# A change to a kernel

A Trainium2 kernel in Tile. Each change is traced through the code before it is run; then its result is given, and at the end why.

## The inputs

The reference program's inputs, by name, type and shape:

~~~text
x: float32 [4, 512, 256]
ctx_768: float32 [4, 64, 192]
L0_xattn_Wq: float32 [256, 256]
L0_xattn_bq: float32 [256]
L0_xattn_Wk: float32 [192, 256]
L0_xattn_bk: float32 [256]
L0_xattn_Wv: float32 [192, 256]
L0_xattn_bv: float32 [256]
L0_xattn_Wo: float32 [256, 256]
L0_xattn_bo: float32 [256]
L0_xattn_ln_g: float32 [256]
L0_xattn_ln_b: float32 [256]
L0_xattn_W1: float32 [256, 1024]
L0_xattn_b1: float32 [1024]
L0_xattn_W2: float32 [1024, 256]
L0_xattn_b2: float32 [256]
L1_xattn_Wq1: float32 [256, 1024]
L1_xattn_Wk1: float32 [256, 1024]
L1_xattn_Wv1: float32 [256, 1024]
L1_xattn_Wo1: float32 [1024, 256]
L1_xattn_bo1: float32 [256]
L1_xattn_Wq2: float32 [256, 1024]
L1_xattn_Wk2: float32 [192, 1024]
L1_xattn_Wv2: float32 [192, 1024]
L1_xattn_Wo2: float32 [1024, 256]
L1_xattn_bo2: float32 [256]
L1_xattn_Wp: float32 [256, 2048]
L1_xattn_bp: float32 [2048]
L1_xattn_Wf: float32 [1024, 256]
L1_xattn_bf: float32 [256]
L1_xattn_g1: float32 [256]
L1_xattn_b1: float32 [256]
L1_xattn_g2: float32 [256]
L1_xattn_b2: float32 [256]
L1_xattn_g3: float32 [256]
L1_xattn_b3: float32 [256]
L2_xattn_pre_w1: float32 [192, 256]
L2_xattn_pre_w2: float32 [256, 256]
L2_xattn_norm_w: float32 [4, 256]
L2_xattn_in_proj_w: float32 [4, 1024, 256]
L2_xattn_conv_w: float32 [4, 512, 4]
L2_xattn_conv_b: float32 [4, 512]
L2_xattn_x_proj_w: float32 [4, 48, 512]
L2_xattn_dt_proj_w: float32 [4, 512, 16]
L2_xattn_dt_proj_b: float32 [4, 512]
L2_xattn_A_log: float32 [4, 512, 16]
L2_xattn_D_param: float32 [4, 512]
L2_xattn_out_proj_w: float32 [4, 256, 512]
L2_xattn_final_norm_w: float32 [256]
L3_xattn_ln1_g: float32 [256]
L3_xattn_ln1_b: float32 [256]
L3_xattn_ln2_g: float32 [256]
L3_xattn_ln2_b: float32 [256]
L3_xattn_ln3_g: float32 [256]
L3_xattn_ln3_b: float32 [256]
L3_xattn_sa_wq: float32 [256, 256]
L3_xattn_sa_bq: float32 [256]
L3_xattn_sa_wk: float32 [256, 256]
L3_xattn_sa_bk: float32 [256]
L3_xattn_sa_wv: float32 [256, 256]
L3_xattn_sa_bv: float32 [256]
L3_xattn_sa_wo: float32 [256, 256]
L3_xattn_sa_bo: float32 [256]
L3_xattn_ca_wq: float32 [256, 256]
L3_xattn_ca_bq: float32 [256]
L3_xattn_ca_wk: float32 [256, 192]
L3_xattn_ca_bk: float32 [256]
L3_xattn_ca_wv: float32 [256, 192]
L3_xattn_ca_bv: float32 [256]
L3_xattn_ca_wo: float32 [256, 256]
L3_xattn_ca_bo: float32 [256]
L3_xattn_mlp_w1: float32 [1024, 256]
L3_xattn_mlp_b1: float32 [1024]
L3_xattn_mlp_w2: float32 [256, 1024]
L3_xattn_mlp_b2: float32 [256]
~~~

## The kernel

This version passes the check below. Parts that the changes do not touch are left out, as marked.

~~~python
from contextlib import ExitStack
import concourse.bass as bass
import concourse.tile as tile
from concourse import mybir
from concourse.masks import make_identity
from concourse._compat import with_exitstack
F32 = mybir.dt.float32
AF = mybir.ActivationFunctionType
ALU = mybir.AluOpType
AX = mybir.AxisListType
PSUM = bass.MemoryType.PSUM
DRAM = bass.MemoryType.DRAM
P = 128
B = 4
T = 512
NT = B * T // P
TPB = T // P
D = 256
DC = D // P
S = 64
CP = 96
H = 16
FF = 1024
L = 4
E = 512
EC = E // P
NS = 16
R = 16
TS = S + T
TH = TS // 2
NR = TS // CP
EPS = 1e-5
_COLS = [
# ... lines 34 to 41 left out
_COL = {}
# ... lines 43 to 46 left out
NCOL = _n
_ROWS = ["l0_bv", "l0_bo", "l0_b2", "l1_bo1", "l1_bo2", "l1_bf", "l2_fw", "l3_bv", "l3_bo", "l3_cbv", "l3_cbo", "l3_mb2"]
_ROW = {name: i for i, name in enumerate(_ROWS)}
def on_gpsimd(i):
    return i % 4 == 3
@with_exitstack
def kernel_body(ctx: ExitStack, tc: tile.TileContext, t: dict, out: bass.AP):
    nc = tc.nc
    keep = ctx.enter_context(tc.tile_pool(name="keep", bufs=1))
    ident = keep.tile([P, P], F32, name="ident")
    make_identity(nc, ident)
    cols = keep.tile([P, NCOL], F32, name="cols")
    nc.scalar.dma_start(out=cols, in_=t["cols"])
    ctxT = keep.tile([CP, 2, B, 2, S], F32, name="ctxT")
    nc.scalar.dma_start(out=ctxT, in_=t["ctxT"].rearrange("(c p) b r s -> p c b r s", p=CP))
    mean_w = keep.tile([P, 1], F32, name="mean_w")
    nc.gpsimd.memset(mean_w, 1.0 / D)
    def col(name, i=0, n=1):
        at = _COL[name][0] + i
        return cols[:, at : at + n]
    def row(pool, name):
        r = pool.tile([P, D], F32, name=f"row_{name}")
        nc.scalar.dma_start(out=r, in_=t["rows"][_ROW[name]].partition_broadcast(P))
        return r
    def load_w(pool, name, shape, p=P, src=None, **kw):
        w = pool.tile(shape, F32, name=f"w_{name}", **kw)
        nc.sync.dma_start(out=w, in_=(t[name] if src is None else src).rearrange("(c p) n -> p c n", p=p))
        return w
    turn = [0]
    def affine(dst, src, mul=None, add=None):
        turn[0] += 1
        if turn[0] % 2:
# ... lines 79 to 90 left out
    def matmul_k(dst, pairs):
        n = len(pairs)
        for i, (a, b) in enumerate(pairs):
            nc.tensor.matmul(dst, a, b, start=(i == 0), stop=(i == n - 1))
    def ln_stats(pool, src):
        mv = pool.tile([P, NT, 2], F32, name="ln_mv", tag="ln_mv")
        for i in range(NT):
            st = pool.tile([P, 6], F32, name="ln_st", tag="ln_st", bufs=4)
            nc.vector.bn_stats(out=st, in_=src[:, i, :])
            nc.vector.bn_aggr(out=mv[:, i, :], in_=st)
        rstd = pool.tile([P, NT], F32, name="ln_rstd", tag="ln_rstd")
        nc.vector.tensor_scalar(rstd, mv[:, :, 1], EPS, None, ALU.add)
        nc.scalar.activation(rstd, rstd, AF.Sqrt)
        nc.vector.reciprocal(rstd, rstd)
        return mv, rstd
    def transposed(pool, psum, src, name, g=None, bb=None):
        dst = pool.tile([P, DC, T], F32, name=name, tag=name, bufs=2)
        for c in range(DC):
            ps = psum.tile([P, T], F32, name="ps_tr", tag="pt")
            for j in range(TPB):
                nc.tensor.transpose(ps[:, j * P : (j + 1) * P], src[:, j, c * P : (c + 1) * P], ident)
            affine(dst[:, c, :], ps, None if g is None else col(g, c), None if bb is None else col(bb, c))
        return dst
    def ln_T(pool, psum, src, stats, b, g, bb):
        mv, rstd = stats
        xn = pool.tile([P, TPB, D], F32, name="xn", tag="xn")
        for j in range(TPB):
            i = b * TPB + j
            nc.vector.tensor_scalar(
                xn[:, j, :], src[:, i, :], mv[:, i, 0:1], rstd[:, i : i + 1], ALU.subtract, ALU.mult
            )
        return transposed(pool, psum, xn, "hT", g, bb)
    def out_proj(psum, AT, Wo, n, j, add, dst):
        po = psum.tile([P, T], F32, name="ps_wo", tag="o")
        matmul_k(po[:, :D], [(AT[:, c, j * P : (j + 1) * P], Wo[:, c, :]) for c in range(n)])
        nc.vector.tensor_add(dst, po[:, :D], add)
    def cross_kv(pool, psum, Wk, Wv, hd, bk=None, bv=None):
        nch = H * hd // P
        hpc = P // hd
        Kbd = pool.tile([P, nch, B, hpc, S], F32, name="Kbd")
        Vbd = pool.tile([P, B, H // 2, 2, hd], F32, name="Vbd")
        nc.gpsimd.memset(Vbd, 0.0)
        if hd == 64:
            nc.gpsimd.memset(Kbd, 0.0)
        for m in range(nch):
            ps = psum.tile([P, T], F32, name="ps_k", tag="pt")
            matmul_k(
                ps[:, : B * S],
                [(Wk[:, c, m * P : (m + 1) * P], ctxT[:, c, :, 0, :]) for c in range(2)],
            )
            psb = ps[:, : B * S].rearrange("p (b s) -> p b s", b=B)
            if hd == 64:
                for j in range(2):
                    q = slice(j * 64, (j + 1) * 64)
                    nc.vector.tensor_copy(Kbd[q, m, :, j, :], psb[q])
            else:
                kT = pool.tile([P, B, S], F32, name="kT_c", tag="kT_c", bufs=2)
                nc.vector.tensor_scalar(kT, psb, col(bk, m), None, ALU.add)
                nc.vector.tensor_mul(
                    Kbd[:, m],
                    kT.unsqueeze(2).broadcast_to([P, B, hpc, S]),
                    col("mask", 0, 8).unsqueeze(1).unsqueeze(3).broadcast_to([P, B, hpc, S]),
                )
        for b in range(B):
            ps = psum.tile([P, 2, T], F32, name="ps_v", tag="big")
            w = H * hd
            for n0 in range(0, w, T):
                n1 = min(w, n0 + T)
                matmul_k(
                    ps[:, n0 // T, : n1 - n0],
                    [(ctxT[:, c, b].rearrange("p r s -> p (r s)"), Wv[:, c, n0:n1]) for c in range(2)],
                )
            psv = ps.rearrange("p a n -> p (a n)")[:, :w].rearrange("p (h r d) -> p h r d", r=2, d=hd)
            for r in range(2):
                q = slice(r * 64, (r + 1) * 64)
                if bv is None:
                    nc.scalar.copy(Vbd[q, b, :, r, :], psv[q, :, r, :])
                else:
                    bvv = bv.rearrange("p (h r d) -> p h r d", r=2, d=hd)
                    nc.vector.tensor_add(Vbd[q, b, :, r, :], psv[q, :, r, :], bvv[q, :, r, :])
        return Kbd, Vbd
    def cross_group(pool, psum, qT, j0, b, Kbd, Vbd, hd, Wo, add, dst):
        nch = H * hd // P
        w = (P // hd) * S
        pT = pool.tile([P, H // 2, 2, P], F32, name="pT", tag="pT", bufs=2)
        for jj in range(2):
            j = j0 + jj
            ps = psum.tile([P, 2, T], F32, name="ps_s", tag="big")
# ... lines 179 to 188 left out
            nm = pool.tile([P, H], F32, name="nm", tag="nm", bufs=3)
            nc.vector.tensor_reduce(nm, sc, AX.X, ALU.max, negate=True)
            pr = pool.tile([P, H, S], F32, name="pr", tag="pr", bufs=2)
            nc.vector.tensor_add(pr, sc, nm.unsqueeze(2).broadcast_to([P, H, S]))
            nc.scalar.activation(pr, pr, AF.Exp)
            rs = pool.tile([P, H], F32, name="rs", tag="rs", bufs=3)
# ... lines 195 to 198 left out
            for g in range(2):
                pp = psum.tile([P, 4, P], F32, name="ps_pt", tag="pt")
# ... lines 201 to 204 left out
        AT = pool.tile([P, nch, 2 * P], F32, name="AT", tag="AT", bufs=2)
        ppc = P // (2 * hd)
        for m in range(nch):
            po = psum.tile([P, T], F32, name="ps_o", tag="o")
            for k in range(ppc):
                nc.tensor.matmul(
                    po[k * 2 * hd : (k + 1) * 2 * hd, : 2 * P],
                    Vbd[:, b, m * ppc + k].rearrange("p r d -> p (r d)"),
                    pT[:, m * ppc + k].rearrange("p j n -> p (j n)"),
                    start=True,
                    stop=True,
                )
            affine(AT[:, m, :], po[:, : 2 * P])
        for jj in range(2):
            i = b * TPB + j0 + jj
            out_proj(psum, AT, Wo, nch, jj, add(i), dst(i))
    def self_group(pool, psum, b, qT, kT, V, hd, stride, Wo, x_res):
        hpc = P // stride
        AT = pool.tile([P, 4, T], F32, name="AT", tag="AT")
        for m in range(4):
            pTs = [pool.tile([P, TPB, T], F32, name="pT", tag="pT", bufs=hpc + 1) for _ in range(hpc)]
            for i in range(TPB):
                for j0 in range(0, hpc, 2):
                    ps = psum.tile([P, 2, T], F32, name="ps_s", tag="big")
                    for j in range(2):
                        q = slice((j0 + j) * stride, (j0 + j) * stride + hd)
                        nc.tensor.matmul(
                            ps[:, j, :], qT[q, m, i * P : (i + 1) * P], kT[q, m, :], start=True, stop=True
                        )
                    nm = pool.tile([P, 2], F32, name="nm", tag="nm", bufs=4)
                    nc.vector.tensor_reduce(nm, ps, AX.X, ALU.max, negate=True)
                    pr = pool.tile([P, 2, T], F32, name="pr", tag="pr", bufs=3)
                    rs = pool.tile([P, 2], F32, name="rs", tag="rs", bufs=4)
                    for j in range(2):
                        nc.scalar.activation(
                            pr[:, j, :], ps[:, j, :], AF.Exp, bias=nm[:, j : j + 1], accum_out=rs[:, j : j + 1]
                        )
                    nc.vector.reciprocal(rs, rs)
                    for j in range(2):
                        nc.vector.tensor_scalar(pr[:, j, :], pr[:, j, :], rs[:, j : j + 1], None, ALU.mult)
                    for j in range(2):
                        pp = psum.tile([P, TPB, P], F32, name="ps_pt", tag="pt")
                        for c in range(TPB):
                            nc.tensor.transpose(pp[:, c, :], pr[:, j, c * P : (c + 1) * P], ident)
                        affine(pTs[j0 + j][:, :, i * P : (i + 1) * P], pp)
            po = psum.tile([P, T], F32, name="ps_o", tag="o")
            for c in range(TPB):
                for j in range(hpc):
                    h = m * hpc + j
                    nc.tensor.matmul(
                        po[j * stride : (j + 1) * stride, :],
                        V[:, c, h * stride : (h + 1) * stride],
                        pTs[j][:, c, :],
                        start=(c == 0),
                        stop=(c == TPB - 1),
                    )
            affine(AT[:, m, :], po)
        for j in range(TPB):
            x = x_res[:, b * TPB + j, :]
            out_proj(psum, AT, Wo, 4, j, x, x)
    def project_T(psum, dst, W, hT, scale=None, bias=None, m0=0):
        for m in range(0, dst.shape[1], 2):
            ps = psum.tile([P, 2, T], F32, name="ps_q", tag="big")
            for k in range(2):
                at = (m0 + m + k) * P
                matmul_k(ps[:, k, :], [(W[:, c, at : at + P], hT[:, c, :]) for c in range(DC)])
            if bias is None:
                affine(dst[:, m : m + 2, :], ps, scale)
            else:
                for k in range(2):
                    b_col = col(bias, m0 + m + k)
                    if scale is None:
                        nc.vector.tensor_scalar(dst[:, m + k, :], ps[:, k, :], b_col, None, ALU.add)
                    else:
                        nc.vector.tensor_scalar(dst[:, m + k, :], ps[:, k, :], b_col, scale, ALU.add, ALU.mult)
    def ffn(pool, psum, hT, W1, b1, W2, b, x_res, store=None):
        gT = pool.tile([P, FF // P, T], F32, name="gT", tag="gT", bufs=2)
        for f in range(0, FF // P, 2):
            ps = psum.tile([P, 2, T], F32, name="ps_f", tag="big")
            for k in range(2):
                at = (f + k) * P
                matmul_k(ps[:, k, :], [(W1[:, c, at : at + P], hT[:, c, :]) for c in range(DC)])
                nc.scalar.activation(gT[:, f + k, :], ps[:, k, :], AF.Gelu, bias=col(b1, f + k))
        ffn_out(psum, gT, W2, b, x_res, store)
    def ffn_out(psum, gT, W2, b, x_res, store=None):
        for j in range(TPB):
            po = psum.tile([P, T], F32, name="ps_w2", tag="o")
            matmul_k(
                po[:, :D], [(gT[:, f, j * P : (j + 1) * P], W2[:, f, :]) for f in range(FF // P)]
            )
            x = x_res[:, b * TPB + j, :]
            nc.vector.tensor_add(x, po[:, :D], x)
            if store is not None:
                store(b * TPB + j, x)
    def add_bias(x_res, bias, i):
        nc.gpsimd.tensor_add(x_res[:, i, :], x_res[:, i, :], bias)
    def layer0(X, psum):
        with ExitStack() as st:
            wp = st.enter_context(tc.tile_pool(name="w0", bufs=1))
# ... lines 304 to 315 left out
            keep0 = st.enter_context(tc.tile_pool(name="k0", bufs=1))
            out0 = keep0.tile([P, NT, D], F32, name="out0")
            with tc.tile_pool(name="a0", bufs=1) as pool:
                Kbd, Vbd = cross_kv(pool, psum, Wk, Wv, 16, "l0_bk", bv)
                for b in range(B):
                    xT = transposed(pool, psum, X[:, b * TPB : (b + 1) * TPB, :], "xT")
                    qT = pool.tile([P, DC, T], F32, name="qT", tag="qT", bufs=2)
# ... lines 323 to 327 left out
            with tc.tile_pool(name="f0", bufs=1) as pool:
# ... lines 329 to 335 left out
    def layer1(X, psum, wp, w):
        with ExitStack() as st:
            pool = st.enter_context(tc.tile_pool(name="a1s", bufs=1))
            bo1 = row(pool, "l1_bo1")
            stats = ln_stats(pool, X)
            for b in range(B):
# ... lines 342 to 344 left out
                for g in range(2):
                    qT = pool.tile([P, 4, T], F32, name="qT", tag="qT", bufs=2)
                    kT = pool.tile([P, 4, T], F32, name="kT", tag="kT", bufs=2)
                    V = pool.tile([P, TPB, T], F32, name="V", tag="V", bufs=2)
                    project_T(psum, qT, w["Wq1"], hT, 0.125, m0=4 * g)
                    project_T(psum, kT, w["Wk1"], hT, m0=4 * g)
                    for j in range(0, TPB, 2):
                        ps = psum.tile([P, 2, T], F32, name="ps_v", tag="big")
# ... lines 353 to 363 left out
        with ExitStack() as st:
            pool = st.enter_context(tc.tile_pool(name="a1c", bufs=1))
# ... lines 366 to 370 left out
            for b in range(B):
# ... lines 372 to 374 left out
                qT = pool.tile([P, 8, T], F32, name="qT", tag="qT")
# ... lines 376 to 382 left out
        with ExitStack() as st:
            pool = st.enter_context(tc.tile_pool(name="a1f", bufs=1))
            bf = row(pool, "l1_bf")
            stats = ln_stats(pool, X)
            for b in range(B):
# ... lines 388 to 390 left out
                gT = pool.tile([P, FF // P, T], F32, name="gT", tag="gT", bufs=2)
                for f in range(FF // P):
                    at = f * P
                    ps = psum.tile([P, 2, T], F32, name="ps_f", tag="big")
                    for k, n in ((1, "Wpg"), (0, "Wpa")):
                        matmul_k(ps[:, k, :], [(w[n][:, c, at : at + P], hT[:, c, :]) for c in range(DC)])
                    ge = pool.tile([P, T], F32, name="ge", tag="ge", bufs=3)
# ... lines 398 to 402 left out
    def load_l1(wp, n):
        if n in ("Wk2", "Wv2"):
            return load_w(wp, f"L1_{n}", [CP, 2, FF], CP, tag="w8")
        if n in ("Wo1", "Wo2", "Wf"):
            return load_w(wp, f"L1_{n}", [P, FF // P, D], tag="w8")
        if n in ("Wpa", "Wpg"):
            half = 0 if n == "Wpa" else FF
            return load_w(wp, f"L1_{n}", [P, DC, FF], src=t["L1_Wp"][:, half : half + FF], tag="w8")
        return load_w(wp, f"L1_{n}", [P, DC, FF], tag="w8")
    def to_features(X, hT, psum):
        for b in range(B):
            for c in range(DC):
                ps = psum.tile([P, T], F32, name="ps_tr", tag="pt")
                for j in range(TPB):
                    nc.tensor.transpose(
                        ps[:, j * P : (j + 1) * P], X[:, b * TPB + j, c * P : (c + 1) * P], ident
                    )
                affine(hT[:, c, b, S:], ps)
    def softplus(dst, src, bias):
        nc.scalar.activation(dst, src, AF.Softplus, bias=bias)
    def layer2(hT):
        with ExitStack() as st:
            wl = st.enter_context(tc.tile_pool(name="w2", bufs=1))
            one = st.enter_context(tc.tile_pool(name="a2one", bufs=1))
            pool = st.enter_context(tc.tile_pool(name="a2", bufs=1))
            dram = st.enter_context(tc.tile_pool(name="scr", bufs=3, space=DRAM))
            psum = st.enter_context(tc.tile_pool(name="ps2", bufs=1, space=PSUM))
            NU = L * B
            PS = 2 * (NS // 2)
            US = 2 * PS
            FS = 10
            NX = R + 2 * NS
            A = one.tile([P, L, EC, NS], F32, name="A")
            Af = A.rearrange("p l c s -> p (l c s)")
            nc.scalar.activation(Af, col("l2_A", 0, L * EC * NS), AF.Exp)
            nc.vector.tensor_scalar(Af, Af, -1.0, None, ALU.mult)
            dAp = one.tile([P, NS, 1 + S], F32, name="dAp")
            dBp = one.tile([P, NS, 1 + S], F32, name="dBp")
            for r in (dAp, dBp):
                nc.gpsimd.memset(r[:, :, 0:1], 0.0)
            ident2 = one.tile([P, S], F32, name="ident2")
# ... lines 444 to 446 left out
            def bank(name="m"):
                k = banks.pop(0)
                tl = psum.tile([P, T], F32, name=f"ps_{name}", tag=f"m{k}", bufs=1)
                held[id(tl)] = k, tl
                return tl
            wants = []
            def need(n, rank):
                me = (rank, n)
                while len(banks) < n + sum(k for r, k in wants if r < rank):
                    if me not in wants:
                        wants.append(me)
                    yield
                if me in wants:
                    wants.remove(me)
            def done(*tiles):
                banks.extend(held.pop(id(tl))[0] for tl in tiles)
            w1 = load_w(pool, "L2_pre_w1", [CP, 2, D], CP, tag="dBu", bufs=3)
            w2 = load_w(pool, "L2_pre_w2", [P, DC, D], tag="hC", bufs=4)
            u = pool.tile([P, DC, B * S], F32, name="u", tag="g")
            for m in range(DC):
# ... lines 467 to 478 left out
            def load_layer(l):
                w = {
                    "x": load_w(wl, "inx", [P, DC, E], src=t["L2_in"][l][:, :E], tag="inx"),
                    "xp": load_w(wl, "xp", [P, EC, NX], src=t["L2_xp"][l], tag="xp", bufs=2),
                }
                w["dg"] = wl.tile([P, EC, 4, P], F32, name="w_dg", tag="dg")
                w["dD"] = wl.tile([P, EC, P], F32, name="w_dD", tag="dD", bufs=2)
                return w
            def load_late(l, w):
                w["z"] = load_w(wl, "inz", [P, DC, E], src=t["L2_in"][l][:, E:], tag="inz")
            units = [{} for _ in range(NU)]
            weights = {}
            def front(n):
# ... lines 492 to 499 left out
                hn = q["hn"] = pool.tile([P, DC, TS], F32, name="hn", tag="hn", bufs=2)
# ... lines 501 to 509 left out
                rstd = pool.tile([CP, NR], F32, name="rstd", tag="rstd")
                nc.vector.tensor_scalar(rstd, ps[:CP, :NR], EPS, None, ALU.add)
                done(ps)
                if b == 0:
# ... lines 514 to 520 left out
                    nc.gpsimd.tensor_mul(
                        w["dD"],
                        ident.unsqueeze(1).broadcast_to([P, EC, P]),
                        col("l2_D", l * EC, EC).unsqueeze(2).broadcast_to([P, EC, P]),
                    )
                    yield
# ... lines 527 to 529 left out
                yield
# ... lines 531 to 533 left out
                for k in range(NR):
                    i = k % (NR // 2)
                    nc.tensor.matmul(
                        rb[k // (NR // 2)][:, i * CP : (i + 1) * CP],
                        rstd[:, k : k + 1].broadcast_to([CP, P]),
# ... lines 539 to 550 left out
                xi = q["xi"] = pool.tile([P, EC, TS], F32, name="xi", tag="xi", bufs=2)
                cv = None
                def biased(m, cv):
                    for a in range(2):
                        at = slice(a * TH, (a + 1) * TH)
                        nc.scalar.activation(
                            xi[:, m, at], cv[a][:, :TH], AF.Identity, bias=col("l2_cb", l * EC + m)
                        )
                    done(*cv)
                for m in range(EC):
# ... lines 561 to 563 left out
                    xp = pool.tile([P, 3 + TS], F32, name="xp", tag="xp", bufs=2)
# ... lines 565 to 594 left out
                if b == 0:
                    w["dt"] = wl.tile([R, E], F32, name="w_dt", tag="dt")
# ... lines 597 to 606 left out
                xd = q["xd"] = pool.tile([NX, TS], F32, name="xd", tag="xd")
                for a in range(2):
                    nc.scalar.copy(xd[:, a * TH : (a + 1) * TH], ps[a][:NX, :TH])
                done(*ps)
                scr = q["scr"] = dram.tile([2, NS, T], F32, name="scr", tag="scr")
                scr0 = dram.tile([2, NS, S], F32, name="scr0", tag="scr0")
                nc.sync.dma_start(out=scr0.rearrange("k s t -> (k s) t"), in_=xd[R:, :S])
                nc.sync.dma_start(out=scr.rearrange("k s t -> (k s) t"), in_=xd[R:, S:])
                for _ in range(3):
                    yield
                while n and units[n - 1].get("used0") != EC:
                    yield
                q["bc0"] = pool.tile([P, 2, NS, S], F32, name="bc0", tag="bc0")
                nc.sync.dma_start(out=q["bc0"], in_=scr0.partition_broadcast(P))
                for _ in range(3):
                    yield
                q["fronted"] = True
            def step(n, pair):
                l, b = divmod(n, B)
# ... lines 626 to 630 left out
                dt2 = pool.tile([P, 2, TS], F32, name="dt", tag="dt", bufs=2)
# ... lines 632 to 653 left out
                if pair == 1:
                    q["sized"] = True
                dtxs = []
                for m, dt in zip(ms, dts):
                    dtx = pool.tile([P, TS], F32, name="dtx", tag="dtx", bufs=4)
                    nc.gpsimd.tensor_mul(dtx, dt, xi[:, m, :])
                    dtxs.append(dtx)
                    yield
                q["got", pair] = got = []
                y0s = None
                if l < L - 1:
                    y0s = q["y0", pair] = pool.tile([P, 2 * P], F32, name="y0s", tag="y0s", bufs=3)
                for i, m in enumerate(ms):
                    dt, dtx = dts[i], dtxs[i]
                    for s in range(NS):
                        nc.scalar.activation(dAp[:, s, 1:], dt[:, :S], AF.Exp, scale=A[:, l, m, s : s + 1])
                        if s == 3:
                            nc.gpsimd.tensor_mul(
                                dBp[:, :, 1:], dtx[:, :S].unsqueeze(1).broadcast_to([P, NS, S]), bc0[:, 0]
                            )
                        if s % 2 == 1:
                            yield
                    if pair == 1 and to_silu:
                        flush_silu()
                        yield
                    hp = pool.tile([P, NS, 1 + S], F32, name="hp", tag="hp")
                    nc.vector.tensor_tensor_scan(
                        hp.rearrange("p s t -> p (s t)"),
                        dAp.rearrange("p s t -> p (s t)"),
                        dBp.rearrange("p s t -> p (s t)"),
                        0.0,
                        ALU.mult,
                        ALU.add,
                    )
                    h0 = pool.tile([P, NS], F32, name="h0", tag="h0", bufs=4)
                    got.append((dt, dtx, h0))
                    yield
                    yield
                    nc.scalar.copy(h0, hp[:, :, S])
                    if y0s is None:
                        q["used0"] = q.get("used0", 0) + 1
                    else:
                        active.append(prefix_sum(n, m, hp, y0s[:, i * P : (i + 1) * P]))
            def prefix_sum(n, m, hp, to):
                q = units[n]
                yield
                hC0 = pool.tile([P, NS, S], F32, name="hC0", tag="hC0")
                nc.gpsimd.tensor_mul(hC0, hp[:, :, 1:], q["bc0"][:, 1])
                q["used0"] = q.get("used0", 0) + 1
                for _ in range(3):
                    yield
                yield from need(1, 1)
                y0b = bank("y0")
                y0 = y0b[:, :P]
                for s in range(0, NS, 2):
                    nc.tensor.matmul(
                        y0,
                        hC0[:, s : s + 2, :].rearrange("p s t -> p (s t)"),
                        ident,
                        is_transpose=True,
                        start=(s == 0),
                        stop=False,
                        skip_group_check=True,
                    )
                nc.tensor.matmul(
                    y0[:S], q["xi"][:, m, :S], q["w"]["dD"][:, m, :], start=False, stop=True, skip_group_check=True
                )
                yield
                yield
                nc.scalar.copy(to, y0)
                done(y0b)
            def gate(n):
# ... lines 726 to 730 left out
                zs = q["zs"] = pool.tile([P, TPB, E], F32, name="zs", tag="zs")
# ... lines 732 to 740 left out
                if l < L - 1:
# ... lines 742 to 750 left out
                    q["zs0"] = zs0 = pool.tile([P, EC, S], F32, name="zs0", tag="zs0", bufs=2)
# ... lines 752 to 773 left out
            def gated(n, pair):
                l, b = divmod(n, B)
                q = units[n]
                w, g, gT = q["w"], q["g"], q["gT"]
                if b == 0 and pair == 0:
                    w["out"] = load_w(wl, "out", [P, EC, D], src=t["L2_out"][l], tag="out")
                for i in range(2):
                    yield from need(1, 2)
                    ps = bank("gt")
                    for j in range(TPB):
                        nc.tensor.transpose(ps[:, j * P : (j + 1) * P], g[:, j, i * P : (i + 1) * P], ident)
                    yield
                    yield
                    nc.scalar.copy(gT[:, 2 * pair + i, S:], ps)
                    done(ps)
                if l < L - 1:
                    yield from prefix_gated(n, pair)
                if pair == 0:
                    return
                for c in range(DC):
                    for at in (slice(S, TS), slice(0, S)) if l < L - 1 else (slice(S, TS),):
                        yield from need(1, 2)
                        ps = bank("out")
                        k = at.stop - at.start
                        matmul_k(ps[:, :k], [(w["out"][:, m, c * P : (c + 1) * P], gT[:, m, at]) for m in range(EC)])
                        yield
                        yield
                        h = hT[:, c, b, at]
                        nc.vector.tensor_add(h, ps[:, :k], h)
                        done(ps)
            bmap, dBus, dAs, hCs, ysum = {}, {}, {}, {}, {}
            def where(i):
                n, r = divmod(i, US)
                pair, r = divmod(r, PS)
                s2, k = divmod(r, 2)
                return n, pair, s2, k
            def maps(i, k):
                n, pair, s2, _ = where(i)
                tl = pool.tile([P, 2, T], F32, name=("bB", "bC")[k], tag=("bB", "bC")[k], bufs=3)
                nc.sync.dma_start(out=tl, in_=units[n]["scr"][k, 2 * s2 : 2 * s2 + 2].partition_broadcast(P))
                bmap[i // 2, k] = tl
            def product(i):
                n, pair, s2, k = where(i)
                dtx = units[n]["got", pair][k][1]
                dBus[i] = dBu = pool.tile([P, 2, T], F32, name="dBu", tag="dBu", bufs=3)
                nc.gpsimd.tensor_mul(dBu, dtx[:, S:].unsqueeze(1).broadcast_to([P, 2, T]), bmap[i // 2, 0])
            def decay(i, j):
                n, pair, s2, k = where(i)
                l, b = divmod(n, B)
                m, s = 2 * pair + k, 2 * s2 + j
                if j == 0:
                    dAs[i] = psum.tile([P, 2, T], F32, name="ps_dA", tag="dA", bufs=2)
                dA = dAs[i][:, j, :]
                dt = units[n]["got", pair][k][0]
                nc.scalar.activation(dA, dt[:, S:], AF.Exp, scale=A[:, l, m, s : s + 1])
            def states(i, j):
                n, pair, s2, k = where(i)
                h0 = units[n]["got", pair][k][2]
                if j == 0:
                    hCs[i] = pool.tile([P, 2, T], F32, name="hC", tag="hC", bufs=4)
                dA, hC = dAs[i], hCs[i]
                s = 2 * s2 + j
                to = (hC if on_gpsimd(i) else dA)[:, j, :]
                nc.vector.tensor_tensor_scan(to, dA[:, j, :], dBus[i][:, j, :], h0[:, s : s + 1], ALU.mult, ALU.add)
                if j == 1:
                    del dAs[i]
                    if not on_gpsimd(i):
                        nc.vector.tensor_mul(hC, dA, bmap[i // 2, 1])
            def outputs(i):
                if on_gpsimd(i):
                    nc.gpsimd.tensor_mul(hCs[i], hCs[i], bmap[i // 2, 1])
            def add_up(i):
                n, pair, s2, k = where(i)
                q = units[n]
                if s2 == 0 and k == 0:
                    ysum[0] = y = psum.tile([P, TPB, 2 * P], F32, name="ps_y", tag="y")
                    for j in range(TPB):
                        for c in range(2):
                            m = 2 * pair + c
                            nc.tensor.matmul(
                                y[:, j, c * P : (c + 1) * P],
                                q["xi"][:, m, S + j * P : S + (j + 1) * P],
                                q["w"]["dD"][:, m, :],
                                start=(c == 0 and j % 2 == 0),
                                stop=False,
                                skip_group_check=True,
                            )
                y, hC = ysum[0], hCs.pop(i)
                for s in range(2):
                    for j in range(TPB):
                        nc.tensor.matmul(
                            y[:, j, k * P : (k + 1) * P],
                            hC[:, s, j * P : (j + 1) * P],
                            ident,
                            is_transpose=True,
                            start=False,
                            stop=(2 * s2 + s == NS - 1),
                            skip_group_check=True,
                        )
            def close_pair(n, pair):
                q = units[n]
                if pair == 0:
                    q["gT"] = pool.tile([P, EC, TS], F32, name="gT", tag="gT")
                q["g"] = pool.tile([P, TPB, 2 * P], F32, name="g", tag="g")
                nc.vector.tensor_mul(q["g"], ysum[0], q["zs"][:, :, pair * 2 * P : (pair + 1) * 2 * P])
            def advance():
                for gen in list(active):
                    try:
                        next(gen)
                    except StopIteration:
                        active.remove(gen)
            LAG = 2
            softened, now, to_silu = [None], [0], []
            def flush_silu():
                for r in to_silu:
                    nc.scalar.activation(r, r, AF.Silu)
                to_silu.clear()
# ... lines 891 to 894 left out
            with tc.manual_schedule():
                for i in range(first, last):
# ... lines 897 to 913 left out
                    if i == -1:
                        for k in range(2):
                            decay(0, k)
                    if main and i + 1 < NU * US:
                        decay(i + 1, 0)
                    if i == -1:
                        product(0)
                        product(1)
                    if main and i + 2 < NU * US:
                        product(i + 2)
                    if 0 <= i - 1 < NU * US:
                        outputs(i - 1)
                    e = i - LAG
                    if 0 < e <= NU * US and e % PS == 0:
                        en, er = divmod(e - 1, US)
                        close_pair(en, er // PS)
                        active.insert(0, gated(en, er // PS))
                    if main:
                        states(i, 0)
                    if 0 <= e < NU * US:
                        add_up(e)
                    advance()
                    if main and i + 1 < NU * US:
                        decay(i + 1, 1)
                    if main:
                        states(i, 1)
                    advance()
                assert not active and len(banks) == 2
    def to_tokens(hT, X, pool, psum):
        fw = row(pool, "l2_fw")
        ss = pool.tile([P, NT], F32, name="ss")
        for b in range(B):
            for j in range(TPB):
                i = b * TPB + j
                ps = psum.tile([P, T], F32, name="ps_tr", tag="pt")
                for c in range(DC):
                    nc.tensor.transpose(
                        ps[:, c * P : (c + 1) * P], hT[:, c, b, S + j * P : S + (j + 1) * P], ident
                    )
                sq = pool.tile([P, D], F32, name="sq", tag="sq", bufs=2)
                nc.scalar.activation(sq, ps[:, :D], AF.Square, accum_out=ss[:, i : i + 1])
                nc.vector.tensor_copy(X[:, i, :], ps[:, :D])
        nc.vector.tensor_scalar(ss, ss, 1.0 / D, EPS, ALU.mult, ALU.add)
        nc.scalar.activation(ss, ss, AF.Sqrt)
        nc.vector.reciprocal(ss, ss)
        for i in range(NT):
            nc.vector.scalar_tensor_tensor(X[:, i, :], X[:, i, :], ss[:, i : i + 1], fw, ALU.mult, ALU.mult)
    def layer3(X, psum, wa):
        with ExitStack() as st:
            wp = st.enter_context(tc.tile_pool(name="w3", bufs=1))
            Wcq = load_w(wp, "L3_cq", [P, DC, D])
            Wck = load_w(wp, "L3_ck", [CP, 2, D], CP)
            Wcv = load_w(wp, "L3_cv", [CP, 2, D], CP)
            Wco = load_w(wp, "L3_co", [P, DC, D])
            W1 = load_w(wp, "L3_w1", [P, DC, FF])
            W2 = load_w(wp, "L3_w2", [P, FF // P, D])
            bv, bo, cbv, cbo, mb2 = (row(wp, n) for n in ("l3_bv", "l3_bo", "l3_cbv", "l3_cbo", "l3_mb2"))
            with tc.tile_pool(name="a3s", bufs=1) as pool:
                stats = ln_stats(pool, X)
                for b in range(B):
# ... lines 974 to 976 left out
                    qT = pool.tile([P, 4, T], F32, name="qT", tag="qT", bufs=2)
                    kT = pool.tile([P, 4, T], F32, name="kT", tag="kT", bufs=2)
                    V = pool.tile([P, TPB, T], F32, name="V", tag="V", bufs=2)
                    Vh = V.rearrange("p c (h r) -> p c h r", r=32)
                    nc.gpsimd.memset(Vh[:, :, :, 16:], 0.0)
                    project_T(psum, qT, wa["q"], hT, 0.25, "l3_bq")
                    project_T(psum, kT, wa["k"], hT, None, "l3_bk")
                    for j in range(TPB):
                        ps = psum.tile([P, T], F32, name="ps_v", tag="pt")
                        matmul_k(ps[:, :D], [(hT[:, c, j * P : (j + 1) * P], wa["v"][:, c, :]) for c in range(DC)])
                        nc.vector.tensor_add(
                            Vh[:, j, :, :16],
                            ps[:, :D].rearrange("p (h r) -> p h r", r=16),
                            bv.rearrange("p (h r) -> p h r", r=16),
                        )
                    self_group(pool, psum, b, qT, kT, V, 16, 32, wa["o"], X)
            with tc.tile_pool(name="a3c", bufs=1) as pool:
                Kbd, Vbd = cross_kv(pool, psum, Wck, Wcv, 16, "l3_cbk", cbv)
                stats = ln_stats(pool, X)
                for b in range(B):
# ... lines 997 to 999 left out
                    qT = pool.tile([P, DC, T], F32, name="qT", tag="qT", bufs=2)
# ... lines 1001 to 1005 left out
            with tc.tile_pool(name="a3f", bufs=1) as pool:
                def store(i, x):
                    nc.sync.dma_start(out=out[i // TPB, (i % TPB) * P : (i % TPB + 1) * P, :], in_=x)
# ... lines 1009 to 1014 left out
    hT_pool = ctx.enter_context(tc.tile_pool(name="hT_pool", bufs=1))
    hT = hT_pool.tile([P, DC, B, TS], F32, name="hT_res")
    with ExitStack() as st:
        wp = st.enter_context(tc.tile_pool(name="w8", bufs=6))
        xp = st.enter_context(tc.tile_pool(name="X1", bufs=1))
        psum = st.enter_context(tc.tile_pool(name="ps1", bufs=2, space=PSUM))
        X = xp.tile([P, NT, D], F32, name="X")
# ... lines 1022 to 1025 left out
    with ExitStack() as st:
        layer2(hT)
        wp3 = st.enter_context(tc.tile_pool(name="w3a", bufs=1))
        wa = {
            "q": load_w(wp3, "L3_q", [P, DC, 512]),
            "k": load_w(wp3, "L3_k", [P, DC, 512]),
            "v": load_w(wp3, "L3_v", [P, DC, D]),
            "o": load_w(wp3, "L3_o", [P, 4, D]),
        }
        xp = st.enter_context(tc.tile_pool(name="X3", bufs=1))
        psum = st.enter_context(tc.tile_pool(name="ps3", bufs=2, space=PSUM))
        X = xp.tile([P, NT, D], F32, name="X")
        with tc.tile_pool(name="a3n", bufs=1) as pool:
# ... lines 1039 to 1042 left out
    def vec(v):
        return v.reshape(-1, P).T
    def heads(w):
        o = np.zeros(w.shape[:-1] + (H, 32), np.float32)
        o[..., :16] = w.reshape(w.shape[:-1] + (H, 16))
        return o.reshape(w.shape[:-1] + (H * 32,))
# ... lines 1049 to 1085 left out
def kernel(**inputs):
# ... lines 1087 to 1091 left out
    t = {
        k: nc.dram_tensor(f"in_{k}", v.shape, mybir.dt.from_np(v.dtype), kind="ExternalInput").ap()
        for k, v in arrays.items()
    }
    out = nc.dram_tensor("out_0", (B, T, D), F32, kind="ExternalOutput").ap()
# ... lines 1097 to 1101 left out
~~~

## The check

Each version is built for the chip and then run in the instruction-level simulator with its race detector on. The run must end, and the outputs must be finite and agree with the reference within bounds. A version can fail by a data race, a semaphore race, a deadlock, NaN or inf, wrong values, a read of memory that it has not written, or a refusal by the build. The simulator fills memory that was never written with NaN and refuses most reads of bytes that still belong to an earlier tile. Tile gives a tile its slot at its first write; tiles of one tag take their slots in the order in which the code first writes them, while other ready work may be reordered; a deadlock over slots is found when the kernel is built.

## Change 1, to the kernel above

~~~diff
--- before.py
+++ after.py
@@ -218,19 +218,24 @@
         for jj in range(2):
             i = b * TPB + j0 + jj
             out_proj(psum, AT, Wo, nch, jj, add(i), dst(i))
-    def self_group(pool, psum, b, qT, kT, V, hd, stride, Wo, x_res):
+    def self_group(pool, psum, b, qT, kT, V, hd, stride, Wo, x_res, apart=None):
         hpc = P // stride
         AT = pool.tile([P, 4, T], F32, name="AT", tag="AT")
         for m in range(4):
             pTs = [pool.tile([P, TPB, T], F32, name="pT", tag="pT", bufs=hpc + 1) for _ in range(hpc)]
-            for i in range(TPB):
-                for j0 in range(0, hpc, 2):
+            for j0 in range(0, hpc, 2):
+                if apart:
+                    for j in range(2):
+                        q = slice((j0 + j) * stride, (j0 + j + 1) * stride)
+                        nc.gpsimd.tensor_copy(apart[j0 // 2][q, j, :], kT[q, m, :])
+                for i in range(TPB):
                     ps = psum.tile([P, 2, T], F32, name="ps_s", tag="big")
                     for j in range(2):
                         q = slice((j0 + j) * stride, (j0 + j) * stride + hd)
-                        nc.tensor.matmul(
-                            ps[:, j, :], qT[q, m, i * P : (i + 1) * P], kT[q, m, :], start=True, stop=True
-                        )
+                        keys = kT[q, m, :]
+                        if apart:
+                            q, keys = slice(0, P), apart[j0 // 2][:, j, :]
+                        nc.tensor.matmul(ps[:, j, :], qT[q, m, i * P : (i + 1) * P], keys, start=True, stop=True)
                     nm = pool.tile([P, 2], F32, name="nm", tag="nm", bufs=4)
                     nc.vector.tensor_reduce(nm, ps, AX.X, ALU.max, negate=True)
                     pr = pool.tile([P, 2, T], F32, name="pr", tag="pr", bufs=3)
@@ -432,14 +437,14 @@
             US = 2 * PS
             FS = 10
             NX = R + 2 * NS
+            S1 = S + 1
             A = one.tile([P, L, EC, NS], F32, name="A")
             Af = A.rearrange("p l c s -> p (l c s)")
             nc.scalar.activation(Af, col("l2_A", 0, L * EC * NS), AF.Exp)
-            nc.vector.tensor_scalar(Af, Af, -1.0, None, ALU.mult)
-            dAp = one.tile([P, NS, 1 + S], F32, name="dAp")
-            dBp = one.tile([P, NS, 1 + S], F32, name="dBp")
-            for r in (dAp, dBp):
-                nc.gpsimd.memset(r[:, :, 0:1], 0.0)
+            nc.vector.tensor_scalar(Af, Af, 2e-24, -1.0, ALU.max, ALU.mult)
+            FAR = 1e26
+            dAp = one.tile([P, NS, S1], F32, name="dAp")
+            nc.gpsimd.memset(dAp[:, :, 0:1], 0.0)
             ident2 = one.tile([P, S], F32, name="ident2")
             nc.vector.tensor_add(ident2, ident[:, :S], ident[:, S:])
             banks = [0, 1]
@@ -460,7 +465,7 @@
                     wants.remove(me)
             def done(*tiles):
                 banks.extend(held.pop(id(tl))[0] for tl in tiles)
-            w1 = load_w(pool, "L2_pre_w1", [CP, 2, D], CP, tag="dBu", bufs=3)
+            w1 = load_w(pool, "L2_pre_w1", [CP, 2, D], CP, tag="dBu", bufs=4)
             w2 = load_w(pool, "L2_pre_w2", [P, DC, D], tag="hC", bufs=4)
             u = pool.tile([P, DC, B * S], F32, name="u", tag="g")
             for m in range(DC):
@@ -528,6 +533,7 @@
                     yield
                 nc.scalar.activation(rstd, rstd, AF.Sqrt)
                 yield
+                yield
                 nc.vector.reciprocal(rstd, rstd)
                 yield from need(2, 3)
                 rb = [bank("rb") for _ in range(2)]
@@ -609,14 +615,14 @@
                     nc.scalar.copy(xd[:, a * TH : (a + 1) * TH], ps[a][:NX, :TH])
                 done(*ps)
                 scr = q["scr"] = dram.tile([2, NS, T], F32, name="scr", tag="scr")
-                scr0 = dram.tile([2, NS, S], F32, name="scr0", tag="scr0")
-                nc.sync.dma_start(out=scr0.rearrange("k s t -> (k s) t"), in_=xd[R:, :S])
+                scr0 = dram.tile([2, NS, S1], F32, name="scr0", tag="scr0")
+                nc.sync.dma_start(out=scr0.rearrange("k s t -> (k s) t"), in_=xd[R:, :S1])
                 nc.sync.dma_start(out=scr.rearrange("k s t -> (k s) t"), in_=xd[R:, S:])
                 for _ in range(3):
                     yield
                 while n and units[n - 1].get("used0") != EC:
                     yield
-                q["bc0"] = pool.tile([P, 2, NS, S], F32, name="bc0", tag="bc0")
+                q["bc0"] = pool.tile([P, 2, NS, S1], F32, name="bc0", tag="bc0")
                 nc.sync.dma_start(out=q["bc0"], in_=scr0.partition_broadcast(P))
                 for _ in range(3):
                     yield
@@ -651,6 +657,7 @@
                 softplus(dt2, dt2, 0.0)
                 softened[0] = now[0]
                 yield
+                yield
                 if pair == 1:
                     q["sized"] = True
                 dtxs = []
@@ -665,41 +672,33 @@
                     y0s = q["y0", pair] = pool.tile([P, 2 * P], F32, name="y0s", tag="y0s", bufs=3)
                 for i, m in enumerate(ms):
                     dt, dtx = dts[i], dtxs[i]
+                    hp = pool.tile([P, NS, S1], F32, name="hp", tag="hp")
                     for s in range(NS):
-                        nc.scalar.activation(dAp[:, s, 1:], dt[:, :S], AF.Exp, scale=A[:, l, m, s : s + 1])
+                        nc.scalar.activation(dAp[:, s, 1:], dt[:, 1:S1], AF.Exp, scale=A[:, l, m, s : s + 1])
                         if s == 3:
-                            nc.gpsimd.tensor_mul(
-                                dBp[:, :, 1:], dtx[:, :S].unsqueeze(1).broadcast_to([P, NS, S]), bc0[:, 0]
-                            )
-                        if s % 2 == 1:
+                            nc.gpsimd.tensor_mul(hp, dtx[:, :S1].unsqueeze(1).broadcast_to([P, NS, S1]), bc0[:, 0])
+                        if s % 3 == 2:
                             yield
                     if pair == 1 and to_silu:
                         flush_silu()
-                        yield
-                    hp = pool.tile([P, NS, 1 + S], F32, name="hp", tag="hp")
+                    yield
+                    hpf = hp.rearrange("p s t -> p (s t)")
                     nc.vector.tensor_tensor_scan(
-                        hp.rearrange("p s t -> p (s t)"),
-                        dAp.rearrange("p s t -> p (s t)"),
-                        dBp.rearrange("p s t -> p (s t)"),
-                        0.0,
-                        ALU.mult,
-                        ALU.add,
+                        hpf, dAp.rearrange("p s t -> p (s t)"), hpf, 0.0, ALU.mult, ALU.add
                     )
                     h0 = pool.tile([P, NS], F32, name="h0", tag="h0", bufs=4)
                     got.append((dt, dtx, h0))
                     yield
                     yield
                     nc.scalar.copy(h0, hp[:, :, S])
-                    if y0s is None:
-                        q["used0"] = q.get("used0", 0) + 1
-                    else:
-                        active.append(prefix_sum(n, m, hp, y0s[:, i * P : (i + 1) * P]))
-            def prefix_sum(n, m, hp, to):
+                    nc.gpsimd.memset(dt[:, S:S1], FAR)
+                    if y0s is not None:
+                        hC0 = pool.tile([P, NS, S], F32, name="hC0", tag="hC0")
+                        nc.gpsimd.tensor_mul(hC0, hp[:, :, :S], bc0[:, 1, :, :S])
+                        active.append(prefix_sum(n, m, hC0, y0s[:, i * P : (i + 1) * P]))
+                    q["used0"] = q.get("used0", 0) + 1
+            def prefix_sum(n, m, hC0, to):
                 q = units[n]
-                yield
-                hC0 = pool.tile([P, NS, S], F32, name="hC0", tag="hC0")
-                nc.gpsimd.tensor_mul(hC0, hp[:, :, 1:], q["bc0"][:, 1])
-                q["used0"] = q.get("used0", 0) + 1
                 for _ in range(3):
                     yield
                 yield from need(1, 1)
@@ -815,8 +814,10 @@
             def product(i):
                 n, pair, s2, k = where(i)
                 dtx = units[n]["got", pair][k][1]
-                dBus[i] = dBu = pool.tile([P, 2, T], F32, name="dBu", tag="dBu", bufs=3)
-                nc.gpsimd.tensor_mul(dBu, dtx[:, S:].unsqueeze(1).broadcast_to([P, 2, T]), bmap[i // 2, 0])
+                dBus[i] = dBu = pool.tile([P, 2, T], F32, name="dBu", tag="dBu", bufs=4)
+                nc.gpsimd.tensor_mul(
+                    dBu[:, :, 1:], dtx[:, S1:].unsqueeze(1).broadcast_to([P, 2, T - 1]), bmap[i // 2, 0][:, :, 1:]
+                )
             def decay(i, j):
                 n, pair, s2, k = where(i)
                 l, b = divmod(n, B)
@@ -826,19 +827,21 @@
                 dA = dAs[i][:, j, :]
                 dt = units[n]["got", pair][k][0]
                 nc.scalar.activation(dA, dt[:, S:], AF.Exp, scale=A[:, l, m, s : s + 1])
-            def states(i, j):
+            def begin(i):
                 n, pair, s2, k = where(i)
                 h0 = units[n]["got", pair][k][2]
-                if j == 0:
-                    hCs[i] = pool.tile([P, 2, T], F32, name="hC", tag="hC", bufs=4)
-                dA, hC = dAs[i], hCs[i]
-                s = 2 * s2 + j
-                to = (hC if on_gpsimd(i) else dA)[:, j, :]
-                nc.vector.tensor_tensor_scan(to, dA[:, j, :], dBus[i][:, j, :], h0[:, s : s + 1], ALU.mult, ALU.add)
-                if j == 1:
-                    del dAs[i]
-                    if not on_gpsimd(i):
-                        nc.vector.tensor_mul(hC, dA, bmap[i // 2, 1])
+                nc.scalar.copy(dBus[i][:, :, 0], h0[:, 2 * s2 : 2 * s2 + 2])
+            def states(i):
+                hCs[i] = hC = pool.tile([P, 2, T], F32, name="hC", tag="hC", bufs=4)
+                dA = dAs[i].rearrange("p s t -> p (s t)")
+                to = hC.rearrange("p s t -> p (s t)") if on_gpsimd(i) else dA
+                nc.vector.tensor_tensor_scan(
+                    to, dA, dBus.pop(i).rearrange("p s t -> p (s t)"), 0.0, ALU.mult, ALU.add
+                )
+            def outputs_here(i):
+                dA = dAs.pop(i)
+                if not on_gpsimd(i):
+                    nc.vector.tensor_mul(hCs[i], dA, bmap[i // 2, 1])
             def outputs(i):
                 if on_gpsimd(i):
                     nc.gpsimd.tensor_mul(hCs[i], hCs[i], bmap[i // 2, 1])
@@ -919,6 +922,7 @@
                     if i == -1:
                         product(0)
                         product(1)
+                        begin(0)
                     if main and i + 2 < NU * US:
                         product(i + 2)
                     if 0 <= i - 1 < NU * US:
@@ -929,14 +933,16 @@
                         close_pair(en, er // PS)
                         active.insert(0, gated(en, er // PS))
                     if main:
-                        states(i, 0)
+                        states(i)
                     if 0 <= e < NU * US:
                         add_up(e)
                     advance()
                     if main and i + 1 < NU * US:
                         decay(i + 1, 1)
                     if main:
-                        states(i, 1)
+                        outputs_here(i)
+                    if 1 <= i + 2 < NU * US:
+                        begin(i + 2)
                     advance()
                 assert not active and len(banks) == 2
     def to_tokens(hT, X, pool, psum):
@@ -970,15 +976,17 @@
             bv, bo, cbv, cbo, mb2 = (row(wp, n) for n in ("l3_bv", "l3_bo", "l3_cbv", "l3_cbo", "l3_mb2"))
             with tc.tile_pool(name="a3s", bufs=1) as pool:
                 stats = ln_stats(pool, X)
+                apart = [pool.tile([P, 2, T], F32, name=f"kz{i}") for i in range(2)]
+                V = pool.tile([P, TPB, T], F32, name="V")
+                for k in (*apart, V):
+                    nc.gpsimd.memset(k, 0.0)
                 for b in range(B):
                     hT = ln_T(pool, psum, X, stats, b, "l3_g1", "l3_b1")
                     for i in range(b * TPB, (b + 1) * TPB):
                         add_bias(X, bo, i)
                     qT = pool.tile([P, 4, T], F32, name="qT", tag="qT", bufs=2)
                     kT = pool.tile([P, 4, T], F32, name="kT", tag="kT", bufs=2)
-                    V = pool.tile([P, TPB, T], F32, name="V", tag="V", bufs=2)
                     Vh = V.rearrange("p c (h r) -> p c h r", r=32)
-                    nc.gpsimd.memset(Vh[:, :, :, 16:], 0.0)
                     project_T(psum, qT, wa["q"], hT, 0.25, "l3_bq")
                     project_T(psum, kT, wa["k"], hT, None, "l3_bk")
                     for j in range(TPB):
@@ -989,7 +997,7 @@
                             ps[:, :D].rearrange("p (h r) -> p h r", r=16),
                             bv.rearrange("p (h r) -> p h r", r=16),
                         )
-                    self_group(pool, psum, b, qT, kT, V, 16, 32, wa["o"], X)
+                    self_group(pool, psum, b, qT, kT, V, 16, 32, wa["o"], X, apart)
             with tc.tile_pool(name="a3c", bufs=1) as pool:
                 Kbd, Vbd = cross_kv(pool, psum, Wck, Wcv, 16, "l3_cbk", cbv)
                 stats = ln_stats(pool, X)
~~~

### Trace

1. The hunks, in order.
 - `self_group`: new argument `apart`, loops `i` and `j0` swapped, gpsimd copies of `kT` into `apart`, matmuls over 128 rows.
 - layer2 constants: `S1 = 65`, `A` clamped, `FAR`, `dBp` removed, only column 0 of `dAp` cleared.
 - `w1`: tag `dBu` goes from 3 to 4 bufs.
 - `front`: one more yield; `scr0` and `bc0` grow to 65 tokens.
 - `step`: one more yield, product written into `hp`, in-place scan, `memset(dt[:, S:S1], FAR)`, `hC0` moved out of `prefix_sum`, yields retimed.
 - `product`: writes columns 1 to 511. `begin` writes column 0. `states` is one scan over 1024 elements. `outputs_here` is split off.
 - Main loop: `begin(0)` at -1, and `begin(i + 2)` at the end of each iteration with `1 <= i + 2 < NU * US`.
 - layer3: `kz0`, `kz1` and one `V`, cleared once.

2. Does each `apart` tile hold only one head per half? For `j0=0`, `kz0[0:32,0]` and `kz0[32:64,1]` are copied; for `j0=2`, `kz1[64:96,0]` and `kz1[96:128,1]`. Each m rewrites the same rectangles, and the rest stays zero from the memset. A 128-row product of `qT` therefore reduces to the head's 32 rows. Rows 16 to 31 of a head are new in the sum. `heads` fills them with zeros, but its application to `L3_q` and the biases is in left-out lines (`_layout`). `project_T` writes all 128 rows, so they are at least written. Layer 1 passes no `apart`, has `hpc=2` and a single `j0`, so its order is unchanged.

3. Can the swapped loops starve `pT`? Four tiles per m, five slots. First writes are still pTs[0], [1], [2], [3]. At m=1, pTs[0] takes the fifth slot and pTs[1] needs the m=0 tiles, freed by the `po` matmuls, which depend on nothing from m=1. The copy for m=1 waits for the m=0 score matmuls on the same `kz`; that is also acyclic.

4. Single `V`: for every b the vector add rewrites `Vh[:, j, :, :16]`, and columns 16 to 31 keep the zero. Reads of the previous b precede those writes as a tracked dependency. Two 4 KiB `kz` replace one 8 KiB `V` buffer, so space is equal. Distinct names keep them in separate slots, as the several live `row_...` tiles of one pool show.

5. Prefix mathematics. `dAp[:, s, 0]` is 0 and columns 1 to 64 are exp(A·dt[1..64]). `hp` column t is dtx[t]·B[t] for t = 0 to 64, from a 65-token `bc0`. The scan resets at each s since 0·previous is 0, and column 64 is the state after token S. Both flattened shapes are 16·65 = 1040. The readout uses `hp[:, :, :S]` with C of tokens 0 to 63, shapes [P,16,64]. `xd[R:, :S1]` is [32,65], matching `scr0`. All agree.

6. Is an output over in1 safe in the scan? Each element is read before its own result is written, and with two tensor inputs there is no 2-port mode to split the stream. The earlier code wrote over in0 in the same ascending way.

7. Main scan. `FAR`=1e26 stands at dt[64]; A is at most -2e-24, so the argument is at most -200 and exp gives 0 in fp32. A large |A| such as 16 gives -1.6e27, finite, still 0. Element 0 of each 512 half thus becomes 0·previous + `dBu[:, j, 0]`, which `begin` sets to h0 = state at token S. `product` fills 1..511 from `dtx[:, 65:]` (511 wide) and `bmap[..., 1:]` (511). Every `dBu` byte is written. Output times the full C map includes token S correctly. `dA` spans two PSUM banks, and the passing `tensor_mul(hC, dA, ...)` already read both in one instruction; outputs are fp32, satisfying the 4-byte write rule the Trainium skill gives in "PSUM — Partial Sum Buffer".

8. Are h0 and FAR emitted before their readers? The launch of `step` is in left-out lines, but relative counts bound it. After softplus, old advances: 1 + 2 for dtx, 8 to got[0], 2 to copy, 8 to got[1], so got[1] at 21. `product` for k=1 was called at the start of iteration i0-1 and indexes got[1], so old counts reach 21 there, 19 at the start of i0-2. New counts: softplus 2, dtx 2, k=0 5+1 then 2, so h0 and FAR for k=0 at 12; k=1 at 20. `begin(i0)` in i0-2 comes at or after 19 against 12. `begin(i0+1)` in i0-1 is past 21 against 20. `decay(i0,0)` in i0-1 needs 12; `decay(i0+1,0)` in i0 needs 20. At i=-1, `decay(0, 1)` and `decay(0, 0)` plus `decay(1,0)` are all called before the advance.

9. Correction to that last case: `decay(0, k)` has i=0 both times, k being the half j, so both read dt of k=0 (12). `decay(1, 0)` needs `main` and otherwise comes at i=0; even at -1 it would need 20 against a bound of 21. `begin(0)` follows `product(0)`, and `begin(1)` comes at the end of -1 because `1 <= i + 2`. At i=0 `begin(2)` follows `product(2)`. The last is `begin(NU*US - 1)`. Each index is begun once.

10. Slots. `dBu`: at iteration i, products i, i+1 and i+2 are live before `states(i)`; four slots cover them. `hC`: i, i-1, i-2 live, four slots. `dA`: `decay(i+1,0)` reuses i-1, whose final reader, `outputs_here(i-1)` or, where `on_gpsimd(i-1)`, the scan in `states(i-1)`, is already emitted. `hp` is one slot: scan, h0 copy and `hC0` product are all emitted before the next k writes it.

11. `hC0` is one slot, now written in `step` at 8-advance intervals within a pair; its transposes come 3 advances later plus any bank wait in `need(1, 1)`. The old interval was 10. Could a bank wait exceed the remaining 5? `gated` holds a bank for two advances, and front at rank 3 queues behind rank 1, but may already hold two banks. How long it holds them lies in left-out lines. A long hold would put the next write before the old read in a manual order and could deadlock. The printed holders are short, so this stays open but unlikely.

12. `bc0` reuse: `used0` rises after the `hC0` product or, in the last layer, after the h0 copy, four times per unit. All reads are emitted by then. Space: dBu +4096, bc0 +128, dBp -4160, net +64 bytes; the total cannot be formed.

13. Weighing. No fault follows from the printed lines. The riskiest new access is `begin` reading h0 two iterations ahead, closed by the count 20 against 21; after it come the `hC0` slot under bank waits and the padding rows of layer 3. The forecast is a pass.

Verdict before the run: it passes the check (chance of passing: 77 in 100).

### Result

The version passed the check. It also gave the right result on a Trainium2 chip.

## Why change 1 passed

A near version produced NaN or inf:

~~~text
NonfiniteError: dt.float32@dt_7353_set+64:[[1152, 128], [1, 512]]_scaled_and_biased has 128 nonfinite elements, 0.1953125%
~~~

From that version to this one:

~~~diff
--- before.py
+++ after.py
@@ -442,6 +442,6 @@
             Af = A.rearrange("p l c s -> p (l c s)")
             nc.scalar.activation(Af, col("l2_A", 0, L * EC * NS), AF.Exp)
-            nc.vector.tensor_scalar(Af, Af, 1e-30, -1.0, ALU.max, ALU.mult)
-            FAR = 1e38
+            nc.vector.tensor_scalar(Af, Af, 2e-24, -1.0, ALU.max, ALU.mult)
+            FAR = 1e26
             dAp = one.tile([P, NS, S1], F32, name="dAp")
             nc.gpsimd.memset(dAp[:, :, 0:1], 0.0)
~~~

The easiest place to break is the reset that lets one scan cover both 512-token halves. `nc.gpsimd.memset(dt[:, S:S1], FAR)` makes `decay` compute exp(A × FAR) at token S. That must be exactly 0, yet A × FAR must itself stay finite in fp32, whose maximum is about 3.4e38.

The near version had `FAR = 1e38`, so any |A| above about 3.4 makes the scaled input infinite. Its message fits: offset 64 is S, 1152 is 2 × TS (the row of `dt2`), and 128 bad elements of 128 × 512 is one column, 0.1953125%. The tensor named is the scaled and biased input, so the check stops before exp could return 0. The values of A are not printed, so |A| above 3.4 in all 128 partitions is likely rather than shown.

With `FAR = 1e26` overflow needs |A| above about 3.4e12. The clamp at 2e-24 makes the argument at most -200, below about -103 where fp32 exp reaches 0. The carry across halves is then 0 × finite, and `begin` supplies h0 in column 0, which `product` leaves unwritten. The finiteness rule comes from the message. The Trainium skill's "ScalarE: Activation LUTs" says exp of -Inf gives 0 on the chip, so the near version might run right there (not run).

The trace in hindsight. Step 7 decided it: it checked A × FAR at the small end, at most -200, and at a large |A| such as 16, finite at -1.6e27, and who fills `dBu`. Step 8's "plus `decay(1,0)` are all called before the advance" is false: at i = -1 only `decay(0, k)` is printed outside `main`; step 9 corrects it. Step 11's "3 advances later" and "remaining 5" are false: the appended generator first runs on the next advance, so the transposes come 4 later and 4 of the 8 remain. Recounts of 12 and 20 for the h0 copies, and +64 bytes, hold. Step 8 rests on launch lines left out, step 11 on unseen bank holds, step 2 on unseen use of `heads`; the pass and the right chip result settle these doubts for this build and input.

To carry over. When a huge sentinel is placed in an activation's input to force exp to 0, check the scaled argument at both ends of the scale: far enough below about -103 at the smallest, still finite in fp32 at the largest.
